# A change to a kernel

A Trainium2 kernel in raw Bass. Each change is traced through the code before it is run; then its result is given, and at the end why.

## The inputs

From the reference program:

~~~python
kernel_name = 'mk_decoder_postln_d1_seqx_r8_4ee709'
~~~

The reference program's inputs, by name, type and shape:

~~~text
x: float32 [2, 256, 128]
ctx_1024: float32 [2, 512, 128]
L0_attn_router_w: float32 [1, 128]
L0_attn_router_b: float32 [1]
L0_attn_wq: float32 [256, 128]
L0_attn_wk: float32 [256, 128]
L0_attn_wv: float32 [256, 128]
L0_xattn_Wq: float32 [16, 128, 8]
L0_xattn_bq: float32 [16, 8]
L0_xattn_Wk: float32 [16, 128, 8]
L0_xattn_bk: float32 [16, 8]
L0_xattn_Wv: float32 [16, 128, 8]
L0_xattn_bv: float32 [16, 8]
L0_xattn_Wo: float32 [128, 128]
L0_xattn_bo: float32 [128]
L0_ffn_Wg_s: float32 [256, 128]
L0_ffn_Wu_s: float32 [256, 128]
L0_ffn_Wd_s: float32 [128, 256]
L0_ffn_Wg: float32 [8, 256, 128]
L0_ffn_Wu: float32 [8, 256, 128]
L0_ffn_Wd: float32 [8, 128, 256]
L0_ffn_Wr: float32 [8, 128]
L0_ffn_rb: float32 [8]
~~~

## The kernel

This version passes the check below. Parts that the changes do not touch are left out, as marked.

~~~python
import numpy as np
import concourse.bass as bass
from concourse import mybir
from contextlib import ExitStack
F32 = mybir.dt.float32
BF16 = mybir.dt.bfloat16
F32R = mybir.dt.float32r
ALU = mybir.AluOpType
ACT = mybir.ActivationFunctionType
AX = mybir.AxisListType
P = 128
B, T, S, D = 2, 256, 512, 128
H, DH = 16, 8
INNER, EXPERTS = 256, 8
FFNS = EXPERTS + 1
TT, SC, IC = T // P, S // P, INNER // P
KEEP = T // 2
EPS = 1e-5
SCALE = 1.0 / float(np.sqrt(DH))
BF16_ONES = float(np.array([0x3F803F80], np.uint32).view(np.float32)[0])
Q_PART = [0, 0, 0, 1, 1, 2]
K_PART = [0, 1, 2, 0, 1, 0]
# ... lines 23 to 54 stand in the diff
        def sb(name, shape, dt=F32):
            return ctx.enter_context(nc.sbuf_tensor(name, shape, dt))
        def sem(name):
            return ctx.enter_context(nc.semaphore(name))
        x_sb = sb("x_sb", [P, B * TT, D])
# ... lines 60 to 62 left out
        ctx_sb = sb("ctx_sb", [P, B * S])
        wqb_sb, wkb_sb = sb("wqb_sb", [P, P + 1]), sb("wkb_sb", [P, P + 1])
        wq_sb, bq_sb, wk_sb, bk_sb = wqb_sb[:, 0:P], wqb_sb[:, P:P + 1], wkb_sb[:, 0:P], wkb_sb[:, P:P + 1]
        wv_sb = sb("wv_sb", [P, H * DH])
# ... lines 67 to 70 left out
        wg_sb = sb("wg_sb", [P, FFNS, INNER])
        wu_sb = sb("wu_sb", [P, FFNS, INNER])
        wd_sb = sb("wd_sb", [P, FFNS, IC, D])
        wg_hi, wg_lo, wu_hi, wu_lo = (sb(n, [P, FFNS, INNER], F32R) for n in ("wg_hi", "wg_lo", "wu_hi", "wu_lo"))
        ident = sb("ident", [P, P])
        ident_b = sb("ident_b", [P, P], BF16)
        earlier = sb("earlier", [P, TT, T])
        earlier8 = sb("earlier8", [P, TT, EXPERTS, EXPERTS])
        all_one = sb("all_one", [P, T])
        pick = sb("pick", [P, 2, 2, P])
# ... lines 81 to 84 left out
        rw_wide = sb("rw_wide", [P, B * TT, P])
# ... lines 86 to 89 left out
        pre_ln = sb("pre_ln", [P, B * TT, D])
        x1 = sb("x1", [P, B * TT, D])
        x1_bo = sb("x1_bo", [P, B * TT, D])
        x1t = sb("x1t", [P, B, T])
        k_part = sb("k_part", [P, B, 3, S], BF16)
        k_rest = sb("k_rest", [P, B, S])
        q_part = sb("q_part", [P, B, 3, T], BF16)
        q_rest = sb("q_rest", [P, B, T])
        k_pack = sb("k_pack", [PACK, B, H, S], BF16)
        q_pack = sb("q_pack", [PACK, B, H, T], BF16)
        v_aug = sb("v_aug", [P, B, SC, H, 32])
        neg_max = sb("neg_max", [P, B * GROUPS, TT, GROUPS])
        max_rest = sb("max_rest", [P, TT, GROUPS])
        max_part = sb("max_part", [P, 2, TT, 3, GROUPS], BF16)
        max_t = sb("max_t", [3 * GROUPS, 2, T], BF16)
        probs = sb("probs", [P, 3, GROUPS, T])
        junk = probs[:, :, :, :].rearrange("p s j t -> p (s j) t")
        o_sb = sb("o_sb", [P, 2, T])
        inv_den = sb("inv_den", [P, T])
        ht = sb("ht", [P, T])
        x2 = sb("x2", [P, B * TT, D])
        x2t = sb("x2t", [P, B, T])
        x2t_hi, x2t_lo = sb("x2t_hi", [P, B, T], F32R), sb("x2t_lo", [P, B, T], F32R)
        logits = sb("logits", [P, TT, EXPERTS])
# ... lines 114 to 121 left out
        silu = sb("silu", [P, 2, IC * T])
        scaled = sb("scaled", [P, 2, TT * D])
        hidden = sb("hidden", [P, 2, IC, T])
        out_sb = x1
        ring = [ctx.enter_context(nc.psum_tensor(f"ring{i}", [P, 2, 512], F32)) for i in range(2)]
        e_bank = [ctx.enter_context(nc.psum_tensor(f"e_bank{i}", [P, 512], F32)) for i in range(2)]
        o_bank, y_bank = (ctx.enter_context(nc.psum_tensor(n, [P, 512], F32)) for n in ("o_bank", "y_bank"))
        g_bank, u_bank = ring[1][:, 0, :], ring[1][:, 1, :]
        ld = {n: sem("ld_" + n) for n in ("row", "x0", "x1", "flip0", "flip1", "ctx0", "ctx1", "wk", "wv", "wq", "wo",
                                          "bias", "wg", "wu", "wd")}
        consts = sem("consts")
        pads = sem("pads")
        v_blank = sem("v_blank")
# ... lines 135 to 140 stand in the diff
        v_ready = sem("v_ready")
# ... lines 142 to 148 stand in the diff
        w_hi, w_lo = sem("w_hi"), sem("w_lo")
        g_full, u_full, y_full = sem("g_full"), sem("u_full"), sem("y_full")
        silu_done, hidden_ready, y_free = (sem(n) for n in ("silu_done", "hidden_ready", "y_free"))
# ... lines 152 to 159 stand in the diff
        @block.sync
        def _(sp):
            def load(name, dst, src):
                sp.dma_start(dst, src).then_inc(ld[name], 16)
            load("row", row_sb[:, :], row_router.to_broadcast([P, D + 1]))
# ... lines 165 to 169 left out
            def pack_k(b):
                for n, part in sorted(enumerate(K_PART), key=lambda x: x[1]):
                    sp.wait_ge((k1_ready, k2_ready, k3_ready)[part], b + 1)
                    if n == 0:
                        sp.wait_ge(pads, 2 * b + 1)
                    sp.dma_start(k_pack[DH * n:DH * (n + 1), b, :, :], k_part[:, b, part, :]).then_inc(packed[b], 16)
            def pack_q(b):
                for n, part in enumerate(Q_PART):
                    sp.wait_ge((q1_ready, q2_ready, q3_ready)[part], b + 1)
                    if n == 0:
                        sp.wait_ge(q0_pad if b == 0 else pads, 1 if b == 0 else 2)
                    sp.dma_start(q_pack[DH * n:DH * (n + 1), b, :, :], q_part[:, b, part, :]).then_inc(packed[b], 16)
            pack_k(0)
            pack_q(0)
            load("wg", wg_sb[:, :, :], w_gate)
# ... lines 185 to 191 stand in the diff
                    pack_k(1)
                if g == 1:
                    pack_q(1)
                if g == 2:
                    load("wd", wd_sb[:, :, :, :], w_down)
            out_v = out.rearrange("b (t p) d -> p (b t) d", p=P)
            for b in range(B):
                sp.wait_ge(out_ready, b + 1)
                sp.dma_start(out_v[:, TT * b:TT * b + TT, :], out_sb[:, TT * b:TT * b + TT, :]).then_inc(stored, 16)
            sp.wait_ge(stored, 16 * B)
        @block.gpsimd
        def _(pool):
            steps = [0]
            def link(ins):
                steps[0] += 1
                ins.then_inc(pool_step, 1)
                pool.wait_ge(pool_step, steps[0])
            nc.gpsimd.memset(ident[:, :], 0.0)
            nc.gpsimd.memset(earlier[:, :, :], 1.0)
            link(nc.gpsimd.memset(neg_half[:, :], -0.5))
            nc.gpsimd.affine_select(out=ident[:, :], in_=ident[:, :], compare_op=ALU.not_equal, fill=1.0, base=0,
                                    pattern=[[-1, P]], channel_multiplier=1).then_inc(consts, 1)
            nc.gpsimd.affine_select(out=earlier[:, :, :], in_=earlier[:, :, :], compare_op=ALU.is_gt, fill=0.0,
                                    base=0, pattern=[[P, TT], [-1, T]], channel_multiplier=1).then_inc(consts, 1)
            pool.wait_ge(consts, 2)
            nc.gpsimd.memset(k_pack[:, 0, :, :].rearrange("p h s -> p (h s)").bitcast(F32), BF16_ONES).then_inc(pads, 1)
            def power(k, lo, n=TT):
                pool.wait_ge(var_ready, k + 1)
                nc.gpsimd.tensor_tensor(rstd[:, lo:lo + n], var_eps[:, lo:lo + n], neg_half[:, 0:n],
                                        ALU.pow).then_inc(rstd_ready, 1)
            nc.gpsimd.memset(q_pack[:, 1, :, :].rearrange("p h s -> p (h s)").bitcast(F32), 0.0).then_inc(pads, 1)
            power(0, 0)
            nc.gpsimd.tensor_copy(ident_b[:, :], ident[:, :]).then_inc(consts, 1)
            link(nc.gpsimd.memset(v_aug[:, :, :, :, :], 0.0))
            v_heads = v_aug[:, :, :, :, :].rearrange("p b c (h a) w -> p (b c h) a w", a=2)
            for a in range(2):
                nc.gpsimd.memset(v_heads[:, :, a, 16 + DH * a:16 + DH * (a + 1)], 1.0).then_inc(v_blank, 1)
# ... lines 229 to 232 left out
            link(nc.gpsimd.memset(pick[:, :, :, :], 0.0))
            for part in range(2):
                for pair in range(2):
                    v = pick[:, part, pair, :].rearrange("p (j c) -> p j c", j=4)[:, :, 16 * pair:16 * pair + 16]
                    nc.gpsimd.affine_select(out=v, in_=v, compare_op=ALU.not_equal, fill=1.0, base=-16 * part,
# ... lines 238 to 242 left out
            for b in range(B):
                pool.wait_ge(x1_ready, b + 1)
                for t in range(TT * b, TT * b + TT):
                    last = nc.gpsimd.tensor_tensor(x1_bo[:, t, :], x1[:, t, :], bo_sb, ALU.add)
                last.then_inc(x1_bo_ready, 1)
            def split_weights(k):
                pool.wait_ge(w_hi, k + 1)
                w, hi, lo = ((wg_sb, wg_hi, wg_lo), (wu_sb, wu_hi, wu_lo))[k % 2]
                e = slice(3 * (k // 2), 3 * (k // 2) + 3)
                nc.gpsimd.tensor_tensor(lo[:, e, :], w[:, e, :], hi[:, e, :].bitcast(F32), ALU.subtract).then_inc(w_lo, 1)
            def max_parts(g):
# ... lines 254 to 267 stand in the diff
                if g < 3:
                    split_weights(2 * g)
                    split_weights(2 * g + 1)
                if g == 6:
                    power(2, 0)
            for t in range(TT):
# ... lines 274 to 283 stand in the diff
                m = f - b
                pool.wait_ge(scaled_ready, m + 1)
                if m:
# ... lines 287 to 292 stand in the diff
                act.dma_start(dst, src).then_inc(ld[name], 16)
            load("ctx0", ctx_sb[:, 0:S], ctx_t[:, 0:S])
            load("wk", wkb_sb[:, :], wk_bk)
            load("ctx1", ctx_sb[:, S:2 * S], ctx_t[:, S:2 * S])
# ... lines 297 to 301 left out
            def k1_of(b):
                act.wait_ge(k_full, b + 1)
                nc.scalar.activation(k_part[:, b, 0, :], (g_bank, u_bank)[b][:, 0:S], ACT.Identity,
                                     bias=bk_sb).then_inc(k1_ready, 1)
            def k2_of(b):
# ... lines 307 to 317 stand in the diff
            k2_of(0)
            q1_of(0)
            q2_of(0)
            k2_of(1)
            def scale_rows(f):
                b, e = divmod(f, FFNS)
                if e == FFNS - 1:
# ... lines 325 to 329 left out
                if e == 0:
                    nc.scalar.copy(scaled[:, m % 2, :], y_bank[:, 0:TT * D]).then_inc(scaled_ready, 1)
                else:
                    if e == 1:
                        act.wait_ge(weights_ready, b + 1)
                    for t in range(TT):
                        last = nc.scalar.activation(scaled[:, m % 2, D * t:D * t + D], y_bank[:, D * t:D * t + D],
                                                    ACT.Copy, scale=weight[:, b, t, e - 1:e])
                    last.then_inc(scaled_ready, 1)
            for n in range(STEPS):
                v = n - PV_LAG - 1
                if 0 <= v < UNITS and v % 8 == 7:
                    act.wait_ge(pv_done, v + 1)
                    nc.scalar.copy(o_sb[:, v // 8 % 2, :], o_bank[:, 0:T]).then_inc(o_moved, 1)
                u = n - E_LAG
                if 0 <= u < UNITS:
                    if u >= 3:
                        act.wait_ge(pv_done, u - 2)
                    for half in range(2):
                        act.wait_ge(e_full, 2 * u + half + 1)
                        nc.scalar.activation(probs[:, u % 3, 2 * half:2 * half + 2, :],
                                             e_bank[half][:, :].rearrange("p (j t) -> p j t", j=2), ACT.Exp,
                                             scale=SCALE).then_inc(exp_done, 1)
# ... lines 353 to 364 stand in the diff
                    e = slice(3 * (k // 2), 3 * (k // 2) + 3)
                    if k < 2:
                        act.wait_ge(ld[name], 16)
                    nc.scalar.copy(hi[:, e, :], w[:, e, :]).then_inc(w_hi, 1)
                if n in EXPERT_AT:
                    f = EXPERT_AT[n]
# ... lines 371 to 375 left out
        def _(dve):
            steps = [0]
            def link(ins):
                steps[0] += 1
                ins.then_inc(dve_step, 1)
# ... lines 381 to 389 stand in the diff
                link(last)
                for t in range(lo, lo + TT):
                    last = nc.vector.bn_aggr(moments[:, t, :], stats[:, t, :])
                link(last)
                nc.vector.tensor_scalar(var_eps[:, lo:lo + TT], moments[:, lo:lo + TT, 1], EPS, None,
                                        ALU.add).then_inc(var_ready, 1)
            def normalize(dst, src, lo, k, signal, value):
                dve.wait_ge(rstd_ready, k + 1)
                for t in range(lo, lo + TT):
                    last = nc.vector.tensor_scalar(dst[:, t, :], src[:, t, :], moments[:, t, 0:1], rstd[:, t:t + 1],
                                                   ALU.subtract, ALU.mult)
                last.then_inc(signal, 1)
            nc.vector.memset(warm[:, :], 0.0).then_inc(ready_to_warm, 1)
            nc.vector.memset(all_one[:, :], 1.0)
            nc.vector.memset(q_pack[:, 0, :, :].rearrange("p h s -> p (h s)").bitcast(F32), 0.0).then_inc(q0_pad, 1)
            def row_weights(b):
                dve.wait_ge(ld[f"x{b}"], 16)
                lo = TT * b
                if b == 0:
                    dve.wait_ge(ld["row"], 16)
                for t in range(lo, lo + TT):
                    last = nc.vector.tensor_tensor_reduce(junk[:, t, 0:D], x_sb[:, t, :], rw_w, 1.0, 0.0, ALU.mult,
                                                          ALU.add, rw_dot[:, t:t + 1])
                link(last)
                link(nc.vector.tensor_scalar(rw[:, lo:lo + TT], rw_dot[:, lo:lo + TT], rw_b, None, ALU.add))
                for t in range(lo, lo + TT):
                    last = nc.vector.tensor_scalar(rw_wide[:, t, :], all_one[:, 0:P], rw[:, t:t + 1], None, ALU.mult)
                last.then_inc(rw_ready, 1)
            def k_rest_of(b):
                dve.wait_ge(k1_ready, b + 1)
                nc.vector.scalar_tensor_tensor(out=k_rest[:, b, :], in0=(g_bank, u_bank)[b][:, 0:S], scalar=bk_sb,
                                               in1=k_part[:, b, 0, :], op0=ALU.add,
                                               op1=ALU.subtract).then_inc(k_rest_ready, 1)
            def k3_of(b):
                dve.wait_ge(k2_ready, b + 1)
# ... lines 425 to 435 stand in the diff
                                        ALU.subtract).then_inc(q3_ready, 1)
            def v_of(b):
                dve.wait_ge(v_full, b + 1)
# ... lines 439 to 445 stand in the diff
                    last = nc.vector.tensor_tensor(dst[:, :, :, a, DH * a:DH * (a + 1)], src[:, :, :, a, :],
                                                   bias[:, :, a, :].unsqueeze(1).to_broadcast([P, SC, H // 2, DH]), ALU.add)
                last.then_inc(v_ready, 1)
            def rank_rows(b):
                lo = TT * b
# ... lines 451 to 457 stand in the diff
                                                   accum_out=above[:, lo + t:lo + t + 1])
                    last = nc.vector.scalar_tensor_tensor(out=junk[:, 2 * (lo + t) + 1, :], in0=rows, scalar=rw[:, lo + t:lo + t + 1],
                                                          in1=earlier[:, t, :], op0=ALU.is_equal, op1=ALU.mult,
                                                          accum_out=ties[:, lo + t:lo + t + 1])
                link(last)
                link(nc.vector.tensor_tensor(rank[:, lo:lo + TT], above[:, lo:lo + TT], ties[:, lo:lo + TT], ALU.add))
                link(nc.vector.tensor_scalar(kept[:, lo:lo + TT], rank[:, lo:lo + TT], KEEP - 0.5, None, ALU.is_lt))
            def residual_1(b):
                dve.wait_ge(ld[f"flip{b}"], 16)
                for t in range(TT * b, TT * b + TT):
                    last = nc.vector.scalar_tensor_tensor(out=pre_ln[:, t, :], in0=flip_sb[:, t, :], scalar=kept[:, t:t + 1],
# ... lines 469 to 476 stand in the diff
            moments_of(pre_ln, 0, 0)
            k_rest_of(0)
            normalize(x1, pre_ln, 0, 0, x1_ready, 1)
            k3_of(0)
            copy_x1t(0)
            row_weights(1)
            k_rest_of(1)
            q_rest_of(0)
            q3_of(0)
            rank_rows(1)
            residual_1(1)
            moments_of(pre_ln, TT, 1)
# ... lines 489 to 520 stand in the diff
                link(nc.vector.tensor_scalar(e_one[:, :, :], e_neg[:, :, :], 1.0, None, ALU.add))
                link(nc.vector.reciprocal(prob[:, :, :], e_one[:, :, :]))
                rival = prob[:, :, :].unsqueeze(2).to_broadcast(shape)
                own = prob[:, :, :].unsqueeze(3).to_broadcast(shape)
                nc.vector.tensor_tensor(beat[:, :, :, :], rival, own, ALU.is_gt)
                link(nc.vector.tensor_tensor(tie8[:, :, :, :], rival, own, ALU.is_equal))
                if b == 0:
                    dve.wait_ge(consts, 8)
                link(nc.vector.tensor_tensor(tie8[:, :, :, :], tie8[:, :, :, :], earlier8[:, :, :, :], ALU.mult))
                link(nc.vector.tensor_tensor(beat[:, :, :, :], beat[:, :, :, :], tie8[:, :, :, :], ALU.add))
                link(nc.vector.tensor_reduce(rank8[:, :, :], beat[:, :, :, :], AX.X, ALU.add))
                link(nc.vector.tensor_scalar(top2[:, :, :], rank8[:, :, :], 1.5, None, ALU.is_lt))
                nc.vector.tensor_tensor(weight[:, b, :, :], prob[:, :, :], top2[:, :, :], ALU.mult).then_inc(weights_ready, 1)
            def finish(b):
                f = FFNS * (b + 1) - 1
# ... lines 536 to 539 left out
                for t in range(TT):
                    last = nc.vector.scalar_tensor_tensor(
                        out=pre_ln[:, TT * b + t, :], in0=y_bank[:, D * t:D * (t + 1)],
                        scalar=weight[:, b, t, EXPERTS - 1:EXPERTS], in1=x2[:, TT * b + t, :], op0=ALU.mult, op1=ALU.add)
# ... lines 544 to 549 stand in the diff
                    dve.wait_ge(ring_full, place[("score", n)] + 1)
                    nc.vector.tensor_reduce(neg_max[:, n // GROUPS, :, n % GROUPS], ring_pair(("score", n))[:, :, :], AX.X,
                                            ALU.max, negate=True).then_inc(ring_free, 1)
                if n in EXPERT_AT:
                    f = EXPERT_AT[n]
                    dve.wait_ge(u_full, f + 1)
                    dve.wait_ge(silu_done, f + 1)
                    if f >= 2:
                        dve.wait_ge(y_full, f - 1)
                    nc.vector.tensor_tensor(hidden[:, f % 2, :, :].rearrange("p c t -> p (c t)"), u_bank[:, :], silu[:, f % 2, :],
                                            ALU.mult).then_inc(hidden_ready, 1)
# ... lines 561 to 578 stand in the diff
                    pe.wait_ge(ld["wk"], 16)
                nc.tensor.matmul((g_bank, u_bank)[b][:, 0:S], wk_sb, ctx_sb[:, S * b:S * b + S],
                                 start=True, stop=True).then_inc(k_full, 1)
            def v_proj(b):
# ... lines 583 to 609 stand in the diff
            spread_rows(0)
            k_proj(0)
            k_proj(1)
            v_proj(0)
            v_proj(1)
            x1T(0)
# ... lines 616 to 628 stand in the diff
                b, i, c = u // (GROUPS * SC), u // SC % GROUPS, u % SC
                if c == 0:
                    pe.wait_ge(max_in[GROUPS * b + i], 16)
                for half in range(2):
                    if u >= 1:
                        pe.wait_ge(exp_done, 2 * (u - 1) + half + 1)
                    for jj in range(2):
                        h = GROUPS * (2 * half + jj) + i
                        last = nc.tensor.matmul(e_bank[half][:, T * jj:T * jj + T], k_pack[:, b, h, P * c:P * c + P],
                                                q_pack[:, b, h, :], start=True, stop=True)
                    last.then_inc(e_full, 1)
            def p_v(u):
                b, i, c = u // (GROUPS * SC), u // SC % GROUPS, u % SC
                pe.wait_ge(exp_done, 2 * u + 2)
                if u == 0:
                    pe.wait_ge(v_ready, B)
                if u % 8 == 0 and u:
                    pe.wait_ge(o_moved, u // 8)
                for j in range(4):
                    last = nc.tensor.matmul(o_bank[32 * j:32 * j + 32, 0:T], v_aug[:, b, c, GROUPS * j + i, :],
                                            probs[:, u % 3, j, :], start=(u % 8 == 0), stop=(u % 8 == 7),
# ... lines 650 to 665 stand in the diff
                    pe.wait_ge(consts, 7)
# ... lines 667 to 692 stand in the diff
                    pe.wait_ge(w_lo, 6)
                    pe.wait_ge(ring_free, place[("score", B * H - 1)] + 1)
                pe.wait_ge(x2t_split, b + 1)
                for hi, lo, dst, full, used in ((wg_hi, wg_lo, g_bank, g_full, silu_done),
                                                (wu_hi, wu_lo, u_bank, u_full, hidden_ready)):
                    if f >= 1:
                        pe.wait_ge(used, f)
                    for c in range(IC):
                        col = slice(P * c, P * c + P)
                        for k, (w, x) in enumerate(((hi, x2t_hi), (hi, x2t_lo), (lo, x2t_hi))):
                            last = nc.tensor.matmul(dst[:, T * c:T * c + T], w[:, e, col], x[:, b, :],
                                                    start=(k == 0), stop=(k == 2))
                    last.then_inc(full, 1)
            def down(f):
                e = f % FFNS
# ... lines 708 to 714 stand in the diff
                    pe.wait_ge(scaled_ready, f - f // FFNS)
                for t in range(TT):
                    for c in range(IC):
                        last = nc.tensor.matmul(y_bank[:, D * t:D * t + D], hidden[:, f % 2, c, P * t:P * t + P],
                                                wd_sb[:, e, c, :], start=(c == 0), stop=(c == IC - 1))
                last.then_inc(y_full, 1)
            for n in range(STEPS):
                if n == 0:
                    pe.wait_ge(packed[0], 16 * 2 * SLOTS)
                if n == H:
# ... lines 725 to 744 stand in the diff
           L0_ffn_Wd_s, L0_ffn_Wg, L0_ffn_Wu, L0_ffn_Wd, L0_ffn_Wr, L0_ffn_rb):
    import concourse.bacc as bacc
    from concourse.bass_utils import run_bass_kernel_spmd
    a = np.asarray
    def rows(v):
        return a(v).reshape(B * TT, P, D).transpose(1, 0, 2)
    def by_width(w):
        return a(w).transpose(1, 2, 0).reshape(D, DH * H)
    up = [np.concatenate([a(s)[None], a(w)]) for s, w in
          ((L0_ffn_Wg_s, L0_ffn_Wg), (L0_ffn_Wu_s, L0_ffn_Wu), (L0_ffn_Wd_s, L0_ffn_Wd))]
    arrays = {
        "x_rows": rows(x),
        "x_flip": rows(a(x)[:, ::-1]),
        "row_router": np.concatenate([a(L0_attn_router_w).reshape(1, D), a(L0_attn_router_b).reshape(1, 1)], 1),
        "ctx_t": a(ctx_1024).reshape(B * S, D).T,
        "wq_bq": np.concatenate([by_width(L0_xattn_Wq), a(L0_xattn_bq).T.reshape(P, 1)], 1),
        "wk_bk": np.concatenate([by_width(L0_xattn_Wk), a(L0_xattn_bk).T.reshape(P, 1)], 1),
        "wv": a(L0_xattn_Wv).transpose(1, 0, 2).reshape(D, H * DH),
        "wo_wr": np.concatenate([a(L0_xattn_Wo), a(L0_ffn_Wr).T], 1),
        "bv_bo_br": np.concatenate([a(L0_xattn_bv).ravel(), a(L0_xattn_bo), a(L0_ffn_rb)])[None],
        "w_gate": up[0].transpose(2, 0, 1),
        "w_up": up[1].transpose(2, 0, 1),
        "w_down": up[2].reshape(FFNS, D, IC, P).transpose(3, 0, 2, 1),
# ... lines 768 to 770 left out
    args = [nc.dram_tensor(n, v.shape, mybir.dt.from_np(v.dtype), kind="ExternalInput").ap() for n, v in arrays.items()]
    args.append(nc.dram_tensor("out_dram", (B, T, D), F32, kind="ExternalOutput").ap())
# ... lines 773 to 775 left out
~~~

## The check

Each version is built for the chip and then run in the instruction-level simulator with its race detector on. The run must end, and the outputs must be finite and agree with the reference within bounds. A version can fail by a data race, a semaphore race, a deadlock, NaN or inf, wrong values, a read of memory that it has not written, or a refusal by the build. The simulator fills memory that was never written with NaN and refuses most reads of bytes that still belong to an earlier tile.

## Change 1, to the kernel above

~~~diff
--- before.py
+++ after.py
@@ -23,32 +23,34 @@
 SLOTS, MAX_ROW, PACK = len(Q_PART), 64, 96
 GROUPS = 4
 UNITS = B * GROUPS * SC
-ROUTE_AT = (37, 50)
 E_LAG, PV_LAG = 8, 9
 MAX_LAG = 1
+LATE = ((27, 30, 32, 35), (UNITS + PV_LAG, UNITS + PV_LAG + 2, UNITS + PV_LAG + 4, UNITS + PV_LAG + 5))
+ROUTE_AT = (39, UNITS + PV_LAG + 8)
 def plan():
     extras, experts = {1: [("x1T", 1)], 3: [("q", 1)]}, {}
-    for b, late in ((0, (2, 4, 6, 8)), (1, (1, 3, 5, 6))):
-        done = GROUPS * SC * (b + 1) + PV_LAG
-        for n, kind in zip(late, ("num_den", "attn_out", "x2T", "logits")):
-            extras.setdefault(done + n, []).append((kind, b))
+    for g in range(B * GROUPS):
+        extras.setdefault(GROUPS * (g + 1) + MAX_LAG, []).append(("max_rows", g))
+    for b in range(B):
+        for n, kind in zip(LATE[b], ("num_den", "attn_out", "x2T", "logits")):
+            extras.setdefault(n, []).append((kind, b))
     first = UNITS + PV_LAG
     for f in range(B * FFNS):
         experts[first + f] = f
     return extras, experts, first + B * FFNS
 EXTRAS, EXPERT_AT, STEPS = plan()
-MAX_ROWS_AT = {GROUPS * (g + 1) + MAX_LAG: g for g in range(B * GROUPS)}
-def ring_places():
-    order = [("x1T", 0), ("q", 0)]
+def bank_orders():
+    ring, side = [], [("x1T", 0), ("q", 0)]
     for n in range(STEPS):
-        order += ([("score", n)] if n < B * H else []) + EXTRAS.get(n, [])
-    last_score = order.index(("score", B * H - 1))
+        ring += [("score", n)] if n < B * H else []
+        for item in EXTRAS.get(n, []):
+            (ring if item[0] == "num_den" else side).append(item)
     places, user = {}, [0, 0]
-    for k, item in enumerate(order):
-        pair = 0 if k < 2 or k > last_score else k % 2
+    for k, item in enumerate(ring):
+        pair = k % 2 if item != ("num_den", 1) else 0
         places[item] = (k, pair, user[pair])
         user[pair] = k + 1
-    return places
+    return places, {item: k for k, item in enumerate(side)}
 def decoder_layer(nc, x_rows, x_flip, row_router, ctx_t, wq_bq, wk_bk, wv, wo_wr, bv_bo_br, w_gate, w_up, w_down, out):
     ctx = ExitStack()
     with ctx:
@@ -135,6 +137,7 @@
         q0_pad = sem("q0_pad")
         rw_ready, rw_rows, ready_to_warm = sem("rw_ready"), sem("rw_rows"), sem("ready_to_warm")
         ring_full, ring_free = sem("ring_full"), sem("ring_free")
+        side_full, side_free = sem("side_full"), sem("side_free")
         k_full, v_full = sem("k_full"), sem("v_full")
         k1_ready, k_rest_ready, k2_ready, k3_ready = (sem(n) for n in ("k1", "k_rest_r", "k2", "k3"))
         q1_ready, q2_ready, q3_ready = (sem(n) for n in ("q1", "q2", "q3"))
@@ -142,7 +145,7 @@
         var_ready, rstd_ready = sem("var_ready"), sem("rstd_ready")
         x1_ready, x1_bo_ready = sem("x1_ready"), sem("x1_bo_ready")
         packed = [sem(f"packed{b}") for b in range(B)]
-        parts_ready, rows_full, max_t_ready = sem("parts_ready"), sem("rows_full"), sem("max_t_ready")
+        parts_ready = sem("parts_ready")
         max_in = [sem(f"max_in{g}") for g in range(B * GROUPS)]
         e_full, exp_done, pv_done, o_moved = sem("e_full"), sem("exp_done"), sem("pv_done"), sem("o_moved")
         x2_ready, x2t_split, e_neg_ready = sem("x2_ready"), sem("x2t_split"), sem("e_neg_ready")
@@ -152,8 +155,10 @@
         scaled_ready, added, weights_ready = sem("scaled_ready"), sem("added"), sem("weights_ready")
         out_ready, stored = sem("out_ready"), sem("stored")
         dve_step, pool_step = sem("dve_step"), sem("pool_step")
-        places = ring_places()
+        places, side_place = bank_orders()
         place = {item: k for item, (k, _, _) in places.items()}
+        def side_bank(item):
+            return ring[0][:, 1, :] if item[0] in ("attn_out", "x2T", "logits") and item[1] == 1 else y_bank
         def ring_pair(item):
             return ring[places[item][1]]
         block = ctx.enter_context(nc.Block())
@@ -185,7 +190,7 @@
             load("wu", wu_sb[:, :, :], w_up)
             for g in range(B * GROUPS):
                 b, i = divmod(g, GROUPS)
-                sp.wait_ge(max_t_ready, g + 1)
+                sp.wait_ge(side_free, side_place[("max_rows", g)] + 1)
                 sp.dma_start(q_pack[MAX_ROW:MAX_ROW + 3, b, i:H:GROUPS, :],
                              max_t[:, g % 2, :]).then_inc(max_in[g], 16)
                 if g == 0:
@@ -254,14 +259,14 @@
                 part = max_part[:, g % 2, :, :, :]
                 pool.wait_ge(ring_free, place[("score", GROUPS * (g + 1) - 1)] + 1)
                 if g >= 2:
-                    pool.wait_ge(rows_full, g - 1)
+                    pool.wait_ge(side_full, side_place[("max_rows", g - 2)] + 1)
                 link(nc.gpsimd.tensor_copy(part[:, :, 0, :], neg_max[:, g, :, :]))
                 link(nc.gpsimd.tensor_tensor(max_rest[:, :, :], neg_max[:, g, :, :], part[:, :, 0, :], ALU.subtract))
                 link(nc.gpsimd.tensor_copy(part[:, :, 1, :], max_rest[:, :, :]))
                 nc.gpsimd.tensor_tensor(part[:, :, 2, :], max_rest[:, :, :], part[:, :, 1, :],
                                         ALU.subtract).then_inc(parts_ready, 1)
             def exp_logits(b, t):
-                pool.wait_ge(ring_free, place[("logits", b)] + 1)
+                pool.wait_ge(side_free, side_place[("logits", b)] + 1)
                 nc.gpsimd.tensor_tensor(e_neg[:, t, :], inv_e[:, t, :], logits[:, t, :], ALU.pow).then_inc(e_neg_ready, 1)
             for g in range(B * GROUPS):
                 max_parts(g)
@@ -274,10 +279,8 @@
                 exp_logits(0, t)
             for f in range(B * FFNS):
                 b, e = divmod(f, FFNS)
-                if f == 3:
+                if f == 2:
                     power(3, TT)
-                if f in (7, 8):
-                    exp_logits(1, f - 7)
                 if e == FFNS - 1:
                     power(2 + B + b, TT * b)
                     continue
@@ -287,6 +290,8 @@
                     pool.wait_ge(added, m)
                 x2_b = x2[:, TT * b:TT * b + TT, :].rearrange("p t d -> p (t d)")
                 nc.gpsimd.tensor_tensor(x2_b, x2_b, scaled[:, m % 2, :], ALU.add).then_inc(added, 1)
+                if f in (5, 6):
+                    exp_logits(1, f - 5)
         @block.scalar
         def _(act):
             def load(name, dst, src):
@@ -307,11 +312,11 @@
                 act.wait_ge(k_rest_ready, b + 1)
                 nc.scalar.copy(k_part[:, b, 1, :], k_rest[:, b, :]).then_inc(k2_ready, 1)
             def q1_of(b):
-                act.wait_ge(ring_full, place[("q", b)] + 1)
-                nc.scalar.activation(q_part[:, b, 0, :], ring_pair(("q", b))[:, 0, 0:T], ACT.Identity,
+                act.wait_ge(side_full, side_place[("q", b)] + 1)
+                nc.scalar.activation(q_part[:, b, 0, :], side_bank(("q", b))[:, 0:T], ACT.Identity,
                                      bias=bq_sb).then_inc(q1_ready, 1)
             def q2_of(b):
-                act.wait_ge(ring_free, place[("q", b)] + 1)
+                act.wait_ge(side_free, side_place[("q", b)] + 1)
                 nc.scalar.copy(q_part[:, b, 1, :], q_rest[:, b, :]).then_inc(q2_ready, 1)
             k1_of(0)
             k1_of(1)
@@ -353,12 +358,13 @@
                 if ("q", 1) in EXTRAS.get(n, []):
                     q1_of(1)
                     q2_of(1)
-                if n in MAX_ROWS_AT:
-                    g = MAX_ROWS_AT[n]
-                    act.wait_ge(rows_full, g + 1)
-                    if g >= 2:
-                        act.wait_ge(max_in[g - 2], 16)
-                    nc.scalar.copy(max_t[:, g % 2, :], y_bank[0:3 * GROUPS, 0:T // 2].bitcast(BF16)).then_inc(max_t_ready, 1)
+                for kind, k in EXTRAS.get(n, []):
+                    if kind == "max_rows":
+                        act.wait_ge(side_full, side_place[("max_rows", k)] + 1)
+                        if k >= 2:
+                            act.wait_ge(max_in[k - 2], 16)
+                        nc.scalar.copy(max_t[:, k % 2, :],
+                                       y_bank[0:3 * GROUPS, 0:T // 2].bitcast(BF16)).then_inc(side_free, 1)
                 if 4 <= n < 10:
                     k = n - 4
                     w, hi, name = ((wg_sb, wg_hi, "wg"), (wu_sb, wu_hi, "wu"))[k % 2]
@@ -381,9 +387,12 @@
                 dve.wait_ge(dve_step, steps[0])
             def from_ring(item):
                 dve.wait_ge(ring_full, place[item] + 1)
-                return ring_pair(item)[:, 0, :]
+                return ring_pair(item)
+            def from_side(item):
+                dve.wait_ge(side_full, side_place[item] + 1)
+                return side_bank(item)
             def emptied(item):
-                dve.wait_ge(ring_free, place[item] + 1)
+                dve.wait_ge(side_free, side_place[item] + 1)
             def moments_of(src, lo, k):
                 for t in range(lo, lo + TT):
                     last = nc.vector.bn_stats(stats[:, t, :], src[:, t, :])
@@ -425,11 +434,11 @@
                 nc.vector.tensor_tensor(k_part[:, b, 2, :], k_rest[:, b, :], k_part[:, b, 1, :],
                                         ALU.subtract).then_inc(k3_ready, 1)
             def q_rest_of(b):
-                rows = from_ring(("q", b))
+                rows = from_side(("q", b))
                 dve.wait_ge(q1_ready, b + 1)
                 nc.vector.scalar_tensor_tensor(out=q_rest[:, b, :], in0=rows[:, 0:T], scalar=bq_sb,
                                                in1=q_part[:, b, 0, :], op0=ALU.add,
-                                               op1=ALU.subtract).then_inc(ring_free, 1)
+                                               op1=ALU.subtract).then_inc(side_free, 1)
             def q3_of(b):
                 dve.wait_ge(q2_ready, b + 1)
                 nc.vector.tensor_tensor(q_part[:, b, 2, :], q_rest[:, b, :], q_part[:, b, 1, :],
@@ -439,7 +448,7 @@
                 if b == 0:
                     dve.wait_ge(ld["bias"], 16)
                     dve.wait_ge(v_blank, 2)
-                src = (y_bank, o_bank)[b][:, :].rearrange("p (c h a k) -> p c h a k", c=SC, a=2, k=DH)
+                src = (o_bank, e_bank[1])[b][:, :].rearrange("p (c h a k) -> p c h a k", c=SC, a=2, k=DH)
                 dst = v_aug[:, b, :, :, :].rearrange("p c (h a) w -> p c h a w", a=2)
                 bias = bv_sb.rearrange("p (h a k) -> p h a k", a=2, k=DH)
                 for a in range(2):
@@ -451,7 +460,7 @@
                 if b == 0:
                     dve.wait_ge(consts, 2)
                 dve.wait_ge(rw_rows, b + 1)
-                rows = e_bank[b][:, 0:T]
+                rows = e_bank[0][:, T * b:T * b + T]
                 for t in range(TT):
                     nc.vector.scalar_tensor_tensor(out=junk[:, 2 * (lo + t), :], in0=rows, scalar=rw[:, lo + t:lo + t + 1],
                                                    in1=all_one[:, :], op0=ALU.is_gt, op1=ALU.mult,
@@ -469,8 +478,8 @@
                                                           in1=x_sb[:, t, :], op0=ALU.mult, op1=ALU.add)
                 link(last)
             def copy_x1t(b):
-                rows = from_ring(("x1T", b))
-                nc.vector.tensor_copy(x1t[:, b, :], rows[:, 0:T]).then_inc(ring_free, 1)
+                rows = from_side(("x1T", b))
+                nc.vector.tensor_copy(x1t[:, b, :], rows[:, 0:T]).then_inc(side_free, 1)
             row_weights(0)
             rank_rows(0)
             residual_1(0)
@@ -489,32 +498,39 @@
             def x1_of_1():
                 normalize(x1, pre_ln, TT, 1, x1_ready, 2)
             chores = {0: [x1_of_1], 1: [lambda: k3_of(1)], 2: [lambda: v_of(0)], 4: [lambda: q3_of(1)], 6: [lambda: v_of(1)],
-                      ROUTE_AT[0]: [lambda: route(0)], ROUTE_AT[1]: [lambda: route(1)]}
+                      ROUTE_AT[0]: [lambda: route(0)], ROUTE_AT[1]: [lambda: route(1)],
+                      LATE[0][0] + 1: [lambda: divide(0)], LATE[1][0] + 1: [lambda: divide(1)],
+                      LATE[0][1] + 1: [lambda: x2_of(0)], LATE[1][1] + 1: [lambda: x2_of(1)],
+                      UNITS + PV_LAG + FFNS + 1: [lambda: out_of(0)]}
             def num_den(b):
                 rows = from_ring(("num_den", b))
-                link(nc.vector.reciprocal(inv_den[:, :], rows[:, T:2 * T]))
-                nc.vector.tensor_tensor(ht[:, :], rows[:, 0:T], inv_den[:, :], ALU.mult).then_inc(ring_free, 1)
+                nc.vector.reciprocal(inv_den[:, 0:T // 2], rows[:, 1, 0:T // 2])
+            def divide(b):
+                rows = ring_pair(("num_den", b))
+                link(nc.vector.reciprocal(inv_den[:, T // 2:], rows[:, 1, T // 2:T]))
+                nc.vector.tensor_tensor(ht[:, :], rows[:, 0, 0:T], inv_den[:, :], ALU.mult).then_inc(ring_free, 1)
             def attn_out(b):
-                rows = from_ring(("attn_out", b))
+                rows = from_side(("attn_out", b))
                 lo = TT * b
                 dve.wait_ge(x1_bo_ready, b + 1)
                 nc.vector.tensor_tensor(pre_ln[:, lo:lo + TT, :], rows[:, 0:T].rearrange("p (t d) -> p t d", t=TT),
-                                        x1_bo[:, lo:lo + TT, :], ALU.add).then_inc(ring_free, 1)
+                                        x1_bo[:, lo:lo + TT, :], ALU.add).then_inc(side_free, 1)
                 emptied(("attn_out", b))
                 moments_of(pre_ln, lo, 2 + b)
-                normalize(x2, pre_ln, lo, 2 + b, x2_ready, b + 1)
+            def x2_of(b):
+                normalize(x2, pre_ln, TT * b, 2 + b, x2_ready, b + 1)
             def x2T(b):
-                rows = from_ring(("x2T", b))
+                rows = from_side(("x2T", b))
                 nc.vector.tensor_copy(x2t_hi[:, b, :], rows[:, 0:T])
-                nc.vector.tensor_copy(x2t[:, b, :], rows[:, 0:T]).then_inc(ring_free, 1)
+                nc.vector.tensor_copy(x2t[:, b, :], rows[:, 0:T]).then_inc(side_free, 1)
                 emptied(("x2T", b))
                 nc.vector.tensor_tensor(x2t_lo[:, b, :], x2t[:, b, :], x2t_hi[:, b, :].bitcast(F32),
                                         ALU.subtract).then_inc(x2t_split, 1)
             def add_router_bias(b):
-                rows = from_ring(("logits", b))
+                rows = from_side(("logits", b))
                 for t in range(TT):
                     last = nc.vector.tensor_tensor(logits[:, t, :], rows[:, EXPERTS * t:EXPERTS * (t + 1)], br_sb[:, :], ALU.add)
-                last.then_inc(ring_free, 1)
+                last.then_inc(side_free, 1)
             def route(b):
                 shape = [P, TT, EXPERTS, EXPERTS]
                 dve.wait_ge(e_neg_ready, TT * (b + 1))
@@ -544,6 +560,7 @@
                 last.then_inc(y_free, 1)
                 dve.wait_ge(y_free, b + 1)
                 moments_of(pre_ln, TT * b, 2 + B + b)
+            def out_of(b):
                 normalize(out_sb, pre_ln, TT * b, 2 + B + b, out_ready, b + 1)
             for n in range(STEPS):
                 if n < B * H:
@@ -561,18 +578,20 @@
                     if f == FFNS:
                         finish(0)
                 for kind, k in EXTRAS.get(n, []):
-                    {"num_den": num_den, "attn_out": attn_out, "x2T": x2T, "logits": add_router_bias,
-                     "x1T": copy_x1t, "q": q_rest_of}[kind](k)
+                    if kind != "max_rows":
+                        {"num_den": num_den, "attn_out": attn_out, "x2T": x2T, "logits": add_router_bias,
+                         "x1T": copy_x1t, "q": q_rest_of}[kind](k)
                 for chore in chores.get(n, []):
                     chore()
             finish(1)
+            out_of(1)
         @block.tensor
         def _(pe):
             def ring_bank(item):
                 _, pair, free = places[item]
                 if free:
                     pe.wait_ge(ring_free, free)
-                return ring[pair][:, 0, :]
+                return ring[pair]
             def k_proj(b):
                 pe.wait_ge(ld[f"ctx{b}"], 16)
                 if b == 0:
@@ -583,27 +602,31 @@
                 if b == 0:
                     pe.wait_ge(ld["wv"], 16)
                 for c in range(SC):
-                    last = nc.tensor.matmul((y_bank, o_bank)[b][:, P * c:P * c + P], ctx_sb[:, S * b + P * c:S * b + P * c + P],
+                    last = nc.tensor.matmul((o_bank, e_bank[1])[b][:, P * c:P * c + P], ctx_sb[:, S * b + P * c:S * b + P * c + P],
                                             wv_sb[:, :], start=True, stop=True)
                 last.then_inc(v_full, 1)
+            def to_side(item):
+                if side_place[item]:
+                    pe.wait_ge(side_free, side_place[item])
+                return side_bank(item)
             def transposed(item, src, ready, value):
-                dst = ring_bank(item)
+                dst = to_side(item)
                 pe.wait_ge(ready, value)
                 for t in range(TT):
                     last = nc.tensor.transpose(dst[:, P * t:P * t + P], src(t), ident[:, :])
-                last.then_inc(ring_full, 1)
+                last.then_inc(side_full, 1)
             def q_proj(b):
-                dst = ring_bank(("q", b))
+                dst = to_side(("q", b))
                 if b == 0:
                     pe.wait_ge(ld["wq"], 16)
-                pe.wait_ge(ring_free, place[("x1T", b)] + 1)
-                nc.tensor.matmul(dst[:, 0:T], wq_sb, x1t[:, b, :], start=True, stop=True).then_inc(ring_full, 1)
+                pe.wait_ge(side_free, side_place[("x1T", b)] + 1)
+                nc.tensor.matmul(dst[:, 0:T], wq_sb, x1t[:, b, :], start=True, stop=True).then_inc(side_full, 1)
             def spread_rows(b):
                 if b == 0:
                     pe.wait_ge(consts, 1)
                 pe.wait_ge(rw_ready, b + 1)
                 for t in range(TT):
-                    last = nc.tensor.transpose(e_bank[b][:, P * t:P * t + P], rw_wide[:, TT * b + t, :], ident[:, :])
+                    last = nc.tensor.transpose(e_bank[0][:, T * b + P * t:T * b + P * t + P], rw_wide[:, TT * b + t, :], ident[:, :])
                 last.then_inc(rw_rows, 1)
             def x1T(b):
                 transposed(("x1T", b), lambda t: x1[:, TT * b + t, :], x1_ready, b + 1)
@@ -616,13 +639,13 @@
             q_proj(0)
             spread_rows(1)
             def scores(n):
-                ring_bank(("score", n))
+                dst = ring_bank(("score", n))
                 if n == 0:
                     pe.wait_ge(k_rest_ready, 2)
                 b, i, j = n // H, n // GROUPS % GROUPS, n % GROUPS
                 h = GROUPS * j + i
                 for t in range(TT):
-                    last = nc.tensor.matmul(ring_pair(("score", n))[:, t, :], q_pack[:, b, h, P * t:P * t + P],
+                    last = nc.tensor.matmul(dst[:, t, :], q_pack[:, b, h, P * t:P * t + P],
                                             k_pack[:, b, h, :], start=True, stop=True)
                 last.then_inc(ring_full, 1)
             def scores_t(u):
@@ -650,16 +673,14 @@
                                             tile_position=(0, 32 * j))
                 last.then_inc(pv_done, 1)
             def max_rows(g):
+                dst = to_side(("max_rows", g))
                 pe.wait_ge(parts_ready, g + 1)
                 if g == 0:
                     pe.wait_ge(consts, 3)
-                    pe.wait_ge(v_ready, 1)
-                else:
-                    pe.wait_ge(max_t_ready, g)
-                for t in range(TT):
-                    last = nc.tensor.transpose(y_bank[0:3 * GROUPS, 64 * t:64 * t + 64].bitcast(BF16),
+                for t in range(TT):
+                    last = nc.tensor.transpose(dst[0:3 * GROUPS, 64 * t:64 * t + 64].bitcast(BF16),
                                                max_part[:, g % 2, t, :, :].rearrange("p a j -> p (a j)"), ident_b[:, :])
-                last.then_inc(rows_full, 1)
+                last.then_inc(side_full, 1)
             def num_den(b):
                 dst = ring_bank(("num_den", b))
                 if b == 0:
@@ -667,26 +688,26 @@
                 pe.wait_ge(o_moved, 2 * b + 2)
                 for part in range(2):
                     for pair in range(2):
-                        last = nc.tensor.matmul(dst[:, T * part:T * part + T], pick[:, part, pair, :], o_sb[:, pair, :],
+                        last = nc.tensor.matmul(dst[:, part, 0:T], pick[:, part, pair, :], o_sb[:, pair, :],
                                                 start=(pair == 0), stop=(pair == 1))
                 last.then_inc(ring_full, 1)
             def attn_out(b):
-                dst = ring_bank(("attn_out", b))
+                dst = to_side(("attn_out", b))
                 if b == 0:
                     pe.wait_ge(ld["wo"], 16)
                 pe.wait_ge(ring_free, place[("num_den", b)] + 1)
                 for t in range(TT):
                     last = nc.tensor.matmul(dst[:, D * t:D * t + D], ht[:, P * t:P * t + P], wo_sb, start=True, stop=True)
-                last.then_inc(ring_full, 1)
+                last.then_inc(side_full, 1)
             def x2T(b):
                 transposed(("x2T", b), lambda t: x2[:, TT * b + t, :], x2_ready, b + 1)
             def router(b):
-                dst = ring_bank(("logits", b))
-                pe.wait_ge(ring_free, place[("x2T", b)] + 1)
+                dst = to_side(("logits", b))
+                pe.wait_ge(side_free, side_place[("x2T", b)] + 1)
                 for t in range(TT):
                     last = nc.tensor.matmul(dst[:, EXPERTS * t:EXPERTS * (t + 1)], x2t[:, b, P * t:P * t + P], wr_sb,
                                             start=True, stop=True)
-                last.then_inc(ring_full, 1)
+                last.then_inc(side_full, 1)
             def up(f):
                 b, e = divmod(f, FFNS)
                 if f == 0:
@@ -708,7 +729,7 @@
                 pe.wait_ge(hidden_ready, f + 1)
                 if f == 0:
                     pe.wait_ge(ld["wd"], 16)
-                    pe.wait_ge(max_t_ready, B * GROUPS)
+                    pe.wait_ge(side_free, side_place[("attn_out", 1)])
                 elif e == 0:
                     pe.wait_ge(y_free, f // FFNS)
                 else:
@@ -725,20 +746,17 @@
                     pe.wait_ge(packed[1], 16 * 2 * SLOTS)
                 if n < B * H:
                     scores(n)
-                for kind, k in EXTRAS.get(n, []):
-                    {"num_den": num_den, "attn_out": attn_out, "x2T": x2T, "logits": router,
-                     "x1T": x1T, "q": q_proj}[kind](k)
                 if 0 <= n - E_LAG < UNITS:
                     scores_t(n - E_LAG)
                 if 0 <= n - PV_LAG < UNITS:
                     p_v(n - PV_LAG)
-                if n in MAX_ROWS_AT:
-                    max_rows(MAX_ROWS_AT[n])
                 if n in EXPERT_AT:
-                    f = EXPERT_AT[n]
-                    up(f)
-                    if f >= 1:
-                        down(f - 1)
+                    up(EXPERT_AT[n])
+                for kind, k in EXTRAS.get(n, []):
+                    {"max_rows": max_rows, "num_den": num_den, "attn_out": attn_out, "x2T": x2T, "logits": router,
+                     "x1T": x1T, "q": q_proj}[kind](k)
+                if EXPERT_AT.get(n, 0) >= 1:
+                    down(EXPERT_AT[n] - 1)
             down(B * FFNS - 1)
 def kernel(x, ctx_1024, L0_attn_router_w, L0_attn_router_b, L0_attn_wq, L0_attn_wk, L0_attn_wv, L0_xattn_Wq, L0_xattn_bq,
            L0_xattn_Wk, L0_xattn_bk, L0_xattn_Wv, L0_xattn_bv, L0_xattn_Wo, L0_xattn_bo, L0_ffn_Wg_s, L0_ffn_Wu_s,
~~~

### Trace

1. The diff, hunk by hunk.
- Planning: `LATE`, `ROUTE_AT`, `bank_orders`. Scores and num_den use two-bank pairs ring[0] and ring[1]; x1T, q, max_rows, attn_out, x2T, logits move to a side order.
- Semaphores: adds side_full, side_free; drops rows_full, max_t_ready. `side_bank` gives y_bank, or ring[0][:, 1, :] for the late b=1 items.
- SP and Pool: the max_t DMA, max_part reuse and exp_logits wait on the side semaphores; power(3) moves to f=2, exp_logits(1) to f=5,6.
- ACT: q1_of, q2_of and the max_t copy use the side semaphores.
- DVE: from_side; v_of reads o_bank and e_bank[1]; rank_rows reads halves of e_bank[0]; num_den splits into num_den and `divide`, normalize becomes `x2_of`, `out_of`.
- PE: `to_side`, v_proj and spread_rows banks, num_den into both banks of a pair, max_rows loses its v_ready wait, and extras follow scores_t, p_v and up.

2. Numbers of the plan. UNITS = 2·4·4 = 32 and UNITS + PV_LAG = 41. max_rows g stands at n = 5, 9, ..., 33. The b=0 late items stand at 27, 30, 32, 35; those of b=1 at 41, 43, 45, 46. Experts run at 41..58 and STEPS = 59.

3. Ring order. Scores 0..27 get k = 0..27. At n=27 `("num_den", 0)` follows score 27, so k=28, pair 0, free value 27 from score 26. Score 28 has k=29, pair 1, free 28. Score 29 has k=30, pair 0, free 29. Score 30 has k=31, pair 1, free 30. Score 31 has k=32, pair 0. num_den 1 has k=33, forced to pair 0, free 33, keeping it off g_bank and u_bank.

4. Does ring_free rise in the order of k? On DVE the loop body first runs the score reduction, `.then_inc(ring_free, 1)`, then extras, then chores. At n=27 the reduction of score 27 brings ring_free to 28, and num_den(0) does only `nc.vector.reciprocal(inv_den[:, 0:T // 2], rows[:, 1, 0:T // 2])`, with no increment. At n=28 the reduction of score 28 waits ring_full ≥ 30 and raises ring_free to 29. Only afterwards does chore `LATE[0][0] + 1` = 28 run divide(0), whose last instruction raises it to 30. So the value 29, meant to say that num_den 0 is empty, comes from score 28.

5. Who waits for 29? On PE at n=29, scores(29) calls `ring_bank`, which does `pe.wait_ge(ring_free, free)` with free = 29, then writes `dst[:, t, :]` for t=0,1 into ring[0], both banks. Meanwhile divide(0) reads `rows[:, 1, T // 2:T]` and `rows[:, 0, 0:T]` of the same ring[0]. Another PE wait could cover it. At n=28, scores(28) waits 28, scores_t(20) waits on exp_done and max_in, p_v(19) waits exp_done 40; ACT's exps depend on e_full and pv_done. None follows from divide(0). The extra at n=29, max_rows(6), comes after scores(29). The order is therefore missing: a matmul write can overlap a VectorE read on the same bank and partitions. The Trainium skill's PSUM page says engines touching one bank and quadrant at once collide, with no arbitration.

6. Does attn_out(0) also read ht too early? It waits `place[("num_den", 0)] + 1` = 29, which is early too, but PE has already passed scores(30) at n=30, which waits 30. Since 30 is divide(0)'s own increment, ht is complete.

7. New home of v. `v_of(1)` is chore 6 and reads e_bank[1]. PE writes e_bank[1] next in scores_t(0), half 1, at n=8. Before that, scores(8) has free 7, met by the reduction of score 6 on DVE, which stands before v_of(1) in step 6. scores_t(0) itself waits only max_in[0], which comes from max_rows(0) and needs scores 0..3, Pool, ACT and a DMA. The `v_ready` wait is in p_v(0) at n=9, later. Nothing orders v_of(1)'s read before that matmul. The DMA round trip makes an overlap unlikely in time, yet the ordering edge is missing here as well.

8. Other moved bank uses. v_of(0) reads o_bank, first overwritten by p_v(0), which waits v_ready 2. For e_bank[0], spread_rows(1) writes columns 256..511 and waits rw_ready 2; q_proj(0) before it waits side_free 1 from copy_x1t(0), which DVE runs after rank_rows(0). That closes. rank_rows(1) precedes the DVE step loop, so score 6's increment covers its read before scores_t(0).

9. Side order. Indices: x1T0 0, q0 1, x1T1 2, q1 3, max_rows0 4. `to_side` waits for every earlier item to be freed, so DVE and ACT increments of side_free never compete. max_rows g ≥ 2 reuses max_t after max_in[g-2]; max_part after side_full of g-2. Both close.

10. b=1 tail. num_den 1 waits 33, divide(1) makes 34, and attn_out(1) waits 34 before writing ring[0][:, 1, :], so that count has caught up. down(0) waits side_free at attn_out 1's index, so logits 0 has left y_bank. No cycle appears: num_den(0) at n=27 needs o_moved 2, available from unit 15 at PE step 24, and DVE's step 28 needs ring_full 30 from scores(28), issued without divide.

11. Weighing. The build finds legal operands and no deadlock appears. Two missing orders stand: scores_t(0) against v_of(1) on e_bank[1], and, with a tight gap, scores(29) against divide(0) on ring[0], where one reduction increment releases the writer just before the reader. The second is the firmest. The forecast is a data race on PSUM; wrong values would be its consequence if it were not reported.

Verdict before the run: it fails with a data race (chance of passing: 4 in 100).

### Result

The version failed with a data race.

~~~text
PsumBankConflict: PSUM bank conflict (core 0): PE WRITE(e_bank1) and the earlier DVE READ(e_bank1) both use PSUM bank 5, partitions 0-31, and nothing orders them: the earlier instruction is DVE instruction #68 and engine PE is only synchronized with DVE instructions through #66.
Prior Instruction I-759 : DVE TensorTensor out=[dt.float32@v_aug_set+2088:[[4096, 128], [64, 32], [1, 8]]] in=[dt.float32@e_bank1_set+8:[[512, 128], [16, 32], [1, 8]], dt.float32@bias_sb_set+8:[[264, 128], [0, 4], [16, 8], [1, 8]]] op=AluOpType.add  update:S[v_ready]++1
Current Instruction I-1072 :  PE Matmult out=[dt.float32@e_bank1_set:[[512, 128], [1, 256]]] in=[dt.bfloat16@q_pack_set+2048:[[8192, 96], [1, 256]], dt.bfloat16@k_pack_set+4096:[[16384, 96], [1, 128]]] start_tensor_calc=True stop_tensor_calc=True tile_size=(128, 128) tile_position=(0, 0) 
~~~

## Trying a fix

Step 7 found it: DVE #68 is `v_of(1)`, reading `e_bank1`, and the PE write is `scores_t(0)`, half 1, synchronized only through #66. That half must wait for `v_ready` 2. Steps 4 and 5's early `ring_free` 29 is mended too: `scores(29)` and `attn_out(0)` must wait for `divide(0)`'s 30.

~~~diff
--- before.py
+++ after.py
@@ -50,5 +50,5 @@
         pair = k % 2 if item != ("num_den", 1) else 0
         places[item] = (k, pair, user[pair])
-        user[pair] = k + 1
+        user[pair] = k + (2 if item == ("num_den", 0) else 1)
     return places, {item: k for k, item in enumerate(side)}
 def decoder_layer(nc, x_rows, x_flip, row_router, ctx_t, wq_bq, wk_bk, wv, wo_wr, bv_bo_br, w_gate, w_up, w_down, out):
@@ -654,4 +654,6 @@
                     pe.wait_ge(max_in[GROUPS * b + i], 16)
                 for half in range(2):
+                    if u == 0 and half == 1:
+                        pe.wait_ge(v_ready, B)
                     if u >= 1:
                         pe.wait_ge(exp_done, 2 * (u - 1) + half + 1)
@@ -696,5 +698,5 @@
                 if b == 0:
                     pe.wait_ge(ld["wo"], 16)
-                pe.wait_ge(ring_free, place[("num_den", b)] + 1)
+                pe.wait_ge(ring_free, place[("num_den", b)] + 2 - b)
                 for t in range(TT):
                     last = nc.tensor.matmul(dst[:, D * t:D * t + D], ht[:, P * t:P * t + P], wo_sb, start=True, stop=True)
~~~

`v_of(1)` belongs to DVE step 6 and needs nothing from PE step 8, so the `v_ready` wait closes without a cycle. `scores(29)` now waits for 30, which DVE reaches in step 28 once `scores(28)` is issued; `attn_out(1)` still waits for 34. The main risk is another missing order among the moved banks or the side counts, hidden so far by the early stop at `e_bank1`, possibly in left-out lines. Chance of passing: 85 in 100.

The patched version passed the check.

The pass confirms the order on `e_bank[1]`; no run tested the `ring_free` hunks alone, and no chip ran the patched version. By the code it cures both faults. The hunk in `attn_out` adds no order: `scores(30)` already waited 30 before `attn_out(0)`. The `v_ready` wait in `p_v(0)` is now redundant and could go.

## Why change 1 failed

The deciding rule, from the message and the Trainium skill's PSUM page, is that a PE write and a VectorE read of one bank and quadrant must be ordered. Before the change, V of batch 1 stood in `o_bank`, whose first later writer was `p_v(0)`, behind its `v_ready` wait.

For the second fault, a count names no sender: a wait for a count covers a reader only if that count cannot be reached without the reader's own increment or one ordered after the reader. Before the change, `num_den` freed its bank in its own step, ahead of the next score.

The page says the chip does not arbitrate and colliding readers mostly get wrong data, so a chip is exposed whenever the two overlap.

The trace in hindsight. Step 7 decided the result, and its numbers and step 4's hold on recount. Step 11 called the other pair "the firmest", but the message names the pair met at n=8, long before n=29.

The second fault holds by the code, but the failing run stopped before showing it, and no version with the first fault alone mended was run. The patched version keeps `divide(0)` at n=28 and raises the wait of `scores(29)` instead. The result settles step 7's doubt about timing: the checker wants an order, whatever the DMA delay.

To carry over. When a change gives a temporary result another PSUM bank, find the first later write to that bank and check that a wait for the reader stands before it, since a wait placed for the old bank may come one step too late.
